# A change to a kernel

A Trainium2 kernel in raw Bass. Each change is traced through the code before it is run; then its result is given, and at the end why.

## The inputs

The reference program's inputs, by name, type and shape:

~~~text
x: float32 [32, 100, 256]
ctx_1024: float32 [32, 361, 256]
L0_xattn_Wq: float32 [256, 256]
L0_xattn_bq: float32 [256]
L0_xattn_Wk: float32 [256, 256]
L0_xattn_bk: float32 [256]
L0_xattn_Wv: float32 [256, 256]
L0_xattn_bv: float32 [256]
L0_xattn_gamma: float32 [256]
L0_xattn_beta: float32 [256]
L0_ffn_ln_g: float32 [256]
L0_ffn_ln_b: float32 [256]
L0_ffn_rW: float32 [256, 8]
L0_ffn_rb: float32 [8]
L0_ffn_W1: float32 [8, 256, 512]
L0_ffn_b1: float32 [8, 512]
L0_ffn_W2: float32 [8, 512, 256]
L0_ffn_b2: float32 [8, 256]
~~~

## The kernel

This version passes the check below. Parts that the changes do not touch are left out, as marked.

~~~python
import concourse.bass as bass
from concourse import mybir
from contextlib import ExitStack
FP32 = mybir.dt.float32
BF16 = mybir.dt.bfloat16
I32 = mybir.dt.int32
U32 = mybir.dt.uint32
ALU = mybir.AluOpType
ACT = mybir.ActivationFunctionType
AXIS = mybir.AxisListType
B, Q, D = 32, 100, 256
KEYS = 361
H, DH = 16, 16
E, HF = 8, 512
EPS = 1e-5
KT = 3
KPAD = KT * 128
# ... lines 18 to 22 left out
G = 4
# ... lines 24 to 32 left out
NT = (2 * B * Q + E * 127) // 128
ROW = D + 2
CH = 16
EARLY = 20
LATE = B - EARLY
GROUPS = [slice(0, EARLY), slice(EARLY, B)]
NF = (2 * EARLY * Q - E * 127 + 127) // 128
TILES = [slice(0, NF), slice(NF, NT)]
LOOP = (NF // 4, (NT - 9) // 4)
LOOSE = 24
# ... lines 43 to 46 left out
        self.index = turn * 3 + c if c or isinstance(turn, int) else turn * 3
        self.slot = c % 3
        self.turn = turn + c // 3 if c // 3 else turn
        self.known = isinstance(turn, int)
# ... lines 51 to 54 left out
        self.known = isinstance(turn, int)
        self.base, self.c = turn, c
        self.index = turn * 4 + c if c or self.known else turn * 4
        self.slot = c % 2
        self.ring = c % 4
        self.pair = turn * 2 + c // 2 if c // 2 or self.known else turn * 2
        self.turn = turn + c // 4 if c // 4 else turn
    def later(self, n):
        return Tile(self.base, self.c + n)
def after(eng, sem, value):
    if isinstance(value, int) and value <= 0:
        return
    eng.wait_ge(sem, value)
# ... lines 68 to 101 left out
    before = [o for o in others if o[0] < at(name, here)]
# ... lines 103 to 114 left out
def build(nc, x, ctx_t, wq_t, bq, wk_t, bk, wv_t, bv, gamma, beta, ln_g, ln_b, rw, rb, w1, b1, w2, b2,
          ident_d, route_c, zscr, zf_d, odd_d, out):
    es = ExitStack()
    with es:
        def sem(name):
            return es.enter_context(nc.semaphore(name))
        def sb(stack, name, shape, dt=FP32):
            return stack.enter_context(nc.sbuf_tensor(name, shape, dt))
        def pb(stack, name, shape, dt=FP32):
            return stack.enter_context(nc.psum_tensor(name, shape, dt))
        stack_words = 3 * H * KPAD // 2
        stack_x = sb(es, "stack_x", [128, stack_words + B * D])
# ... lines 127 to 129 left out
        w2_s = stack_x[:, w2_at:w2_at + E * 4 * D].rearrange("p (e c f) -> p e c f", e=E, c=4)
        logits = sb(es, "logits", [Q, B, E])
# ... lines 132 to 139 left out
        w1_s = sb(es, "w1_s", [128, 2, E, HF])
# ... lines 141 to 147 left out
        w1_loaded = sem("w1_loaded")
# ... lines 149 to 153 left out
        x2_stored = sem("x2_stored")
# ... lines 155 to 170 left out
        ln0_all = sb(es, "ln0", [Q, 100])
# ... lines 172 to 175 left out
        choice = sb(es, "choice", [Q, 2, B, E], BF16)
        wq2 = sb(es, "wq2", [Q, B, 2])
        te_i = sb(es, "te_i", [Q, NT], I32)
        count, full, thr, off, rest, step_to = (sb(es, name, [Q, E]) for name in ("count", "full", "thr", "off", "rest", "step_to"))
        count_i = sb(es, "count_i", [Q, 2, E], I32)
# ... lines 181 to 189 stand in the diff
            v_raw[0:Q].rearrange("q n d -> q (n d)"), (LATE, LATE, LATE, 2 * B, 4 * B, 2 * B, 2 * B, (NT - NF) * E, NT - NF))
        pr, high, big = ([per_expert(t) for t in pair] for pair in ((pr0, pr1), (big00, big01), (big10, big11)))
        picks = [per_expert(t.bitcast(BF16)) for t in (picks0, picks1)]
        col = [[col00, col10, col20], [col01, col11, col21]]
# ... lines 194 to 199 left out
        lane_early, tile_hot0 = carve(k_dead, (2 * EARLY * 128, 2 * EARLY * NF))
# ... lines 201 to 207 left out
        b2_s = ct[:].rearrange("p a c k -> p (a c k)")[:, 0:E * D].rearrange("p (e f) -> p e f", e=E)
# ... lines 209 to 211 left out
        route_step, exp_ready, picks_ready, sums_done, sums_read = (sem(k) for k in ("route_step", "exp_ready", "picks_ready", "sums_done", "sums_read"))
        exp_asked, sum_const, lane_ready, lanes_early, lanes_late = (sem(k) for k in ("exp_asked", "sum_const", "lane_ready", "lanes_early", "lanes_late"))
        tile_hot_ready, number_ready, query_ready, picked_done, tiles_known = (
            sem(k) for k in ("tile_hot_ready", "number_ready", "query_ready", "picked_done", "tiles_known"))
# ... lines 216 to 224 left out
        def sum_constants(dve):
            v = nc.vector
            dve.wait_ge(cst_loaded, 16)
            v.memset(ones, 1.0).then_inc(sum_const, 1)
            v.tensor_scalar(earlier, lanes[:, 0:Q], query, None, ALU.is_ge).then_inc(sum_const, 1)
        def ask_exponentials(dve, group):
            v, part = nc.vector, GROUPS[group]
            route(dve, v.tensor_reduce(col[group][0], logits[:, part], AXIS.X, ALU.max))
            v.tensor_tensor(big[group], logits[:, part], over_e(col[group][0]), ALU.subtract).then_inc(exp_asked, 1)
# ... lines 234 to 263 left out
        def store_gates(sp, group):
            part = GROUPS[group]
            sp.wait_ge(gates_ready, 2 * group + 2)
            sp.dma_start(zf_d[part, :, D:ROW].rearrange("b q c -> q b c"), wq2[:, part]).then_inc(gates_stored, 16)
        def sum_choices(pe, bank, group):
            n = GROUPS[group].stop - GROUPS[group].start
            pe.wait_ge(sum_const, 2)
            pe.wait_ge(picks_ready, 2 * group + 2)
            nc.tensor.matmul(bank[0:Q, 0:(n + 1) * E], earlier, picks[group].rearrange("q b e -> q (b e)"), start=True, stop=False)
            for b in range(n):
                last = nc.tensor.matmul(bank[0:Q, (b + 1) * E:(n + 1) * E], ones, over_b(picks[group][:, b], n - b),
                                        start=False, stop=(b == n - 1))
            last.then_inc(sums_done, 1)
# ... lines 277 to 302 left out
        def early_places(dve, bank):
            v = nc.vector
            rows = sum_rows(bank, 0, EARLY)
            v.tensor_copy(base[:, 0:EARLY], rows).then_inc(sums_read, 1)
            route(dve, v.tensor_tensor(high[0], rows, over_b(thr[:], EARLY), ALU.is_ge))
            route(dve, v.tensor_tensor(val[0], rows, over_b(off[:], EARLY), ALU.add))
            v.scalar_tensor_tensor(val[0], high[0], FAR, val[0], ALU.mult, ALU.add).then_inc(sums_read, 1)
            dve.wait_ge(sums_read, 2)
        def late_ends(dve, bank):
            v = nc.vector
            dve.wait_ge(sums_done, 2)
            v.tensor_tensor(base[:, EARLY:], sum_rows(bank, 0, LATE), over_b(count[:], LATE), ALU.add).then_inc(route_step, 1)
# ... lines 315 to 360 left out
        def tile_experts(dve, group):
# ... lines 362 to 375 left out
            v.tensor_scalar(te_i[:, sl], te[group], float(E - 1), None, ALU.min).then_inc(tiles_known, 1)
            dve.wait_ge(tiles_known, group + 1)
        att = ExitStack()
        with att:
            w_qkv = sb(att, "w_qkv", [128, 3, 2, D])
# ... lines 381 to 383 left out
            bv_s = sb(att, "bv_s", [128, D])
            row_c = [sb(att, f"row_c{k}", [Q, D]) for k in range(2)]
            drow = sb(att, "drow", [Q, D])
            dt_s = sb(att, "dt_s", [128, 2, Q])
            q_part = sb(att, "q_part", [128, 3, 3, 2, QPAD], BF16)
            q_rest = sb(att, "q_rest", [128, 2, Q])
# ... lines 390 to 396 stand in the diff
            m_part = sb(att, "m_part", [3 * H, Q], BF16)
            ident_bf = sb(att, "ident_bf", [Q, Q], BF16)
            zt_s = sb(att, "zt_s", [128, G * Q])
            den = sb(att, "den", [Q, H])
            rden = sb(att, "rden", [Q, H])
            zn = sb(att, "zn", [Q, H, DH])
            z_in = sb(att, "z_in", [Q, 3, D])
            u = sb(att, "u", [Q, D])
            y = sb(att, "y", [Q, D])
            xb = sb(att, "xb", [Q, D])
            nmean = sb(att, "nmean", [Q, 1])
# ... lines 408 to 410 left out
            td = sb(att, "td", [Q, D])
            st6 = sb(att, "st6", [Q, 6])
            mv = sb(att, "mv", [Q, 2])
            var = sb(att, "var", [Q, 1])
            var2 = sb(att, "var2", [Q, 2])
            rstd = sb(att, "rstd", [Q, 1])
            rstd2 = sb(att, "rstd2", [Q, 2])
# ... lines 418 to 422 left out
            zft = sb(att, "zft", [128, 2 * Q])
            s_row = [pb(att, f"s_row{k}", [128, 512]) for k in range(2)]
            s_t = [pb(att, f"s_t{k}", [128, 512]) for k in range(2)]
            pj = [pb(att, f"pj{k}", [128, 512]) for k in range(2)]
            zt = pb(att, "zt", [128, 512])
# ... lines 428 to 439 left out
            v01_biased, v2_biased, v_neg_ready, v_ready = sem("v01_biased"), sem("v2_biased"), sem("v_neg_ready"), sem("v_ready")
            s_row_done, max_done = sem("s_row_done"), sem("max_done")
            m_split, mt_done, m_copied = sem("m_split"), sem("mt_done"), sem("m_copied")
            s_t_done, exp_done, p_ready, pv_done = sem("s_t_done"), sem("exp_done"), sem("p_ready"), sem("pv_done")
            zt_copied, zrow_done, z_step = sem("zt_copied"), sem("zrow_done"), sem("z_step")
            zf_stored = [sem(f"zf_stored{k}") for k in range(3)]
            var_ready, var2_ready, rstd_ready, rstd2_ready = sem("var_ready"), sem("var2_ready"), sem("rstd_ready"), sem("rstd2_ready")
            u_ready, nb_ready, nb2_ready, gain_ready = sem("u_ready"), sem("nb_ready"), sem("nb2_ready"), sem("gain_ready")
# ... lines 448 to 453 left out
            ys, idx0, idx1, slot_c, second = carve(idx_at, (2 * D, NT, NT, NT, NT))
            ys = ys.rearrange("p (s d) -> p s d", s=2)
            idx_t = [idx0, idx1]
# ... lines 457 to 463 stand in the diff
            idx_s = sb(att, "idx_s", [128, 2], U32)
            gate = sb(att, "gate", [128, 4])
            b1_k = sb(att, "b1_k", [128, 2, 4])
# ... lines 467 to 471 left out
            gate_ready, y_biased, down_done, y_ready = (sem(k) for k in ("gate_ready", "y_biased", "down_done", "y_ready"))
            w1_copied = sem("w1_copied")
            zeros = stack_x[:, stack_words:stack_words + 640]
# ... lines 475 to 485 left out
            def _(sp):
# ... lines 487 to 492 left out
                sp.dma_start(bv_s[:], bv.unsqueeze(0).broadcast_to([128, D])).then_inc(v_const, 16)
# ... lines 494 to 500 left out
                def later_loads():
                    for dst, src in zip(row_c, (gamma, beta)):
                        sp.dma_start(dst[:], src.unsqueeze(0).broadcast_to([Q, D])).then_inc(tail_const, 16)
                    sp.dma_start(b1_s[:], b1).then_inc(b1_loaded, 16)
                def iteration(turn, i):
                    if isinstance(turn, int) and i == -1:
                        later_loads()
                    for s in range(NG):
# ... lines 509 to 515 left out
                        for d in due(turn, i, s, -1, "SP", "zin"):
                            sp.wait_ge(z_stored[d.slot], 16 * d.turn + 16)
                            rows = zscr[d.slot].rearrange("h q w -> (h q w)").rearrange("(r n) -> r n", n=D)
                            sp.dma_start(z_in[:, d.slot], rows).then_inc(z_loaded[d.slot], 16)
# ... lines 520 to 539 left out
                        for f in due(turn, i, s, -3, "SP", "zf"):
                            sp.wait_ge(zf_ready, f.index + 1)
                            sp.dma_start(zf_d[f.index, :, 0:D], zf_s[:, f.slot]).then_inc(zf_stored[f.slot], 16)
# ... lines 543 to 556 left out
            def _(pool):
# ... lines 558 to 576 left out
                def gather(k):
# ... lines 578 to 594 left out
                def first_gathers():
                    for k in range(3):
                        pool.wait_ge(q_stacked[k], STACK_LOADS * len(range(k, B, 3)))
                        pool.wait_ge(zf_stored[k], 16 * len(range(k, LOOSE, 3)))
# ... lines 599 to 616 left out
                def iteration(turn, i):
# ... lines 618 to 621 left out
                    if isinstance(turn, int) and i == 27:
                        pool.wait_ge(x2_stored, 16 * LOOSE)
                        g.memset(zeros, 0.0).then_inc(zeros_ready, 1)
                    for s in range(NG):
# ... lines 626 to 631 left out
                        for e in due(turn, i, s, -2, "POOL", "xb"):
                            after(pool, y_step, 2 * e.index)
                            g.tensor_tensor(xb[:], x_all[:, e.index, :], row_c[1][:], ALU.add).then_inc(xbeta_ready, 1)
# ... lines 635 to 640 left out
                        for e in due(turn, i, s, -2, "POOL", "y"):
# ... lines 642 to 645 left out
                            g.tensor_tensor(y[:], y[:], xb[:], ALU.add).then_inc(y_step, 1)
                        for e in due(turn, i, s, -2, "POOL", "rstd2"):
                            pool.wait_ge(var2_ready, 3 * e.index + 3)
                            g.tensor_tensor(rstd2[:], var2[:], half[:], ALU.pow).then_inc(rstd2_ready, 1)
                            pool.wait_ge(rstd2_ready, e.index + 1)
                            g.tensor_tensor(nb2[:], nmean[:].broadcast_to([Q, 2]), rstd2[:], ALU.mult).then_inc(nb2_ready, 1)
                            g.tensor_tensor(gain[:], rstd2[:, 0:1], unit[:], ALU.add).then_inc(gain_ready, 1)
# ... lines 653 to 663 left out
                        for e in due(turn, i, s, -2, "POOL", "u"):
# ... lines 665 to 667 left out
                            g.tensor_tensor(u[:], z_in[:, e.slot, :], td[:], ALU.add).then_inc(u_ready, 1)
                        for e in due(turn, i, s, -2, "POOL", "rstd"):
                            pool.wait_ge(var_ready, 2 * e.index + 2)
                            g.tensor_tensor(rstd[:], var[:], half[:, 0:1], ALU.pow).then_inc(rstd_ready, 1)
                            pool.wait_ge(rstd_ready, e.index + 1)
                            g.tensor_tensor(nb[:], nmean[:], rstd[:], ALU.mult).then_inc(nb_ready, 1)
# ... lines 674 to 678 left out
                pool.wait_ge(x2_late, 16 * (B - LOOSE))
# ... lines 680 to 689 left out
            def _(pe):
# ... lines 691 to 693 left out
                def wait_bank_free(users, name, n):
                    other, index = occupant_before(users, name, n)
                    if other in ("v0", "v1"):
                        pe.wait_ge(v01_biased, index + 1)
# ... lines 698 to 715 left out
                def project_keys(a, t):
# ... lines 717 to 721 left out
                    for c in range(2):
                        last = nc.tensor.matmul(pj[1][:, 0:KEYS], wk_s[:, c, t * 128:t * 128 + 128],
                                                ct[:, a.slot, c, 0:KEYS], start=(c == 0), stop=(c == 1))
                    last.then_inc(k_done, 1)
                def transpose_rows(a):
# ... lines 727 to 730 left out
                    for c in range(2):
                        last = nc.tensor.transpose(pj[0][:, c * Q:c * Q + Q], drow[:, c * 128:c * 128 + 128], ident[0:Q, 0:Q])
                    last.then_inc(dt_done, 1)
                def project_queries(a):
                    pe.wait_ge(dt_copied, a.index + 1)
                    wait_bank_free(pj_low, "q", a)
                    for t in range(2):
                        for c in range(2):
                            last = nc.tensor.matmul(pj[0][:, t * Q:t * Q + Q], wq_s[:, c, t * 128:t * 128 + 128],
                                                    dt_s[:, c, :], start=(c == 0), stop=(c == 1))
                    last.then_inc(q_done, 1)
                def project_values(b, kt):
                    if b.known and b.index == 0:
# ... lines 744 to 751 stand in the diff
                    for c in range(2):
                        last = nc.tensor.matmul(bank[:, kt % 2 * D:kt % 2 * D + D], ct[:, b.slot, c, kt * 128:kt * 128 + 128],
                                                wv_s[:, c, :], start=(c == 0), stop=(c == 1))
                    if kt > 0:
                        last.then_inc((v01_done, v2_done)[kt - 1], 1)
# ... lines 757 to 767 left out
                def max_transposed(b):
# ... lines 769 to 772 left out
                    nc.tensor.matmul(tr[0:3 * H, 0:Q], m_rows[:], ident_bf[:], start=True, stop=True).then_inc(mt_done, 1)
                def scores(b, g):
# ... lines 775 to 778 left out
                    for j in range(4):
                        h = 4 * (g // KT) + j
                        last = nc.tensor.matmul(s_t[g % 2][:, j * Q:j * Q + Q], k_stack[:, b.slot, h, kt * 128:kt * 128 + 128],
                                                q_stack[:, b.slot, h, 0:Q], start=True, stop=True)
                    last.then_inc(s_t_done, 1)
                def values(b, quad):
# ... lines 785 to 787 left out
                    pe.wait_ge(p_ready, G * b.index + quad + 1)
                    for kt in range(KT):
                        n = LAST if kt == KT - 1 else 128
                        for j in range(4):
                            last = nc.tensor.matmul(zt[32 * j:32 * j + 32, quad * Q:quad * Q + Q], v_aug[0:n, b.slot, kt * H + 4 * quad + j, :],
                                                    p_t[0:n, quad % 2, kt, j * Q:j * Q + Q], start=(kt == 0), stop=(kt == KT - 1))
                    last.then_inc(pv_done, 1)
                def z_rows(d):
                    pe.wait_ge(zt_copied, d.index + 1)
                    wait_bank_free(tr_users, "z", d)
                    for grp in range(G):
                        last = nc.tensor.transpose(tr[0:Q, grp * 128:grp * 128 + 128], zt_s[:, grp * Q:grp * Q + Q], ident[:])
                    last.then_inc(zrow_done, 1)
                def zf_transposed(f):
                    pe.wait_ge(zf_ready, f.index + 1)
                    wait_bank_free(tr_users, "zft", f)
                    for c in range(2):
                        last = nc.tensor.transpose(tr[:, c * Q:c * Q + Q], zf_s[:, f.slot, c * 128:c * 128 + 128], ident[0:Q, 0:Q])
                    last.then_inc(zft_done, 1)
                def router(f):
# ... lines 808 to 810 left out
                    wait_bank_free(tr_users, "router", f)
                    for c in range(2):
                        last = nc.tensor.matmul(tr[0:Q, 256:256 + E], zft[:, c * Q:c * Q + Q], rw_s[:, c, :], start=(c == 0), stop=(c == 1))
                    last.then_inc(logits_done, 1)
                def pick_slots(group):
                    n, wide = (EARLY, B)[group], 2 * (TILES[group].stop - TILES[group].start)
                    if group == 0:
                        pe.wait_ge(v2_biased, B)
                        pe.wait_ge(lanes_early, 4)
# ... lines 820 to 823 left out
                    for c in range(2):
                        for b in range(n):
                            hot = lane_early[:, c, b] if b < EARLY else lane_late[:, c, b - EARLY]
                            last = nc.tensor.matmul(pick_bank[group][:, 0:wide], hot, picked[group][:, c, b].rearrange("q a t -> q (a t)"),
                                                    start=(c == 0 and b == 0), stop=(c == 1 and b == n - 1))
                    last.then_inc(picked_done, 1)
                def rows_transposed(k):
                    pe.wait_ge(gathered[k.ring], 16 * k.turn + 16)
                    after(pe, zgt_copied, k.index)
                    for c in range(2):
                        last = nc.tensor.transpose(p_zt[:, c * 128:c * 128 + 128], zg[:, k.ring, c * 128:c * 128 + 128], ident[:])
                    last.then_inc(zgt_done, 1)
                def expert(k):
                    return pe.value_load(te_i[0:1, bass.ds(k.index, 1)], min_val=0, max_val=E - 1)
                def up(k):
                    pe.wait_ge(w1_copied, k.index + 1)
                    pe.wait_ge(zgt_copied, k.index + 1)
                    after(pe, gelu_done, 4 * (k.index - 1))
                    for j in range(4):
                        for c in range(2):
                            last = nc.tensor.matmul(p_h[k.slot][:, j * 128:j * 128 + 128],
                                                    w1_k[k.slot][:, c * HF + j * 128:c * HF + j * 128 + 128],
# ... lines 846 to 855 stand in the diff
                    if not k.known or k.index + 2 < NT:
                        rows_transposed(k.later(2))
                    if k.known and k.index == NF - 1:
                        pe.wait_ge(tiles_known, 2)
# ... lines 860 to 862 left out
                def first_rows():
                    pe.wait_ge(max_done, H * B)
                    pe.wait_ge(v01_biased, B)
                    pe.wait_ge(tiles_known, 1)
# ... lines 867 to 872 left out
                def iteration(turn, i):
                    for s in range(NG):
# ... lines 875 to 896 left out
                        for f in due(turn, i, s, -3, "PE", "zft"):
                            zf_transposed(f)
                        for a in due(turn, i, s, 3, "PE", "q"):
                            project_queries(a)
                        for b in due(turn, i, s, 1, "PE", "max"):
# ... lines 902 to 904 left out
                        if isinstance(turn, int) and (i, s) == (-2, 6):
                            pe.wait_ge(route_const, 64)
                            for c in range(2):
# ... lines 908 to 914 stand in the diff
                            sum_choices(pe, sum_bank[1], 1)
                        for group in range(2):
                            if at(f"picks{group}"):
                                pick_slots(group)
                        if at("rows"):
# ... lines 920 to 925 left out
            def _(act):
                def rows_copied(a):
                    act.wait_ge(dt_done, a.index + 1)
                    after(act, q_done, a.index)
                    nc.scalar.activation(dt_s[:, :, :].rearrange("p c k -> p (c k)"), pj[0][:, 0:2 * Q], ACT.Copy).then_inc(dt_copied, 1)
# ... lines 931 to 956 left out
                def normalised(b, dst, ready):
                    nc.scalar.activation(dst[:], x_all[:, b.index, :], ACT.Identity, bias=nb0[:, bass.ds(b.index, 1)],
                                         scale=rstd0[:, bass.ds(b.index, 1)]).then_inc(ready, 1)
                def normalise_u(b):
                    act.wait_ge(nb_ready, b.index + 1)
                    after(act, x2_step, b.index)
                    nc.scalar.activation(y[:], u[:], ACT.Identity, bias=nb[:], scale=rstd[:]).then_inc(y_normalised, 1)
                def normalise_y(b):
                    act.wait_ge(nb2_ready, b.index + 1)
                    act.wait_ge(gain_ready, b.index + 1)
                    after(act, zft_done, b.index - 2)
                    after(act, zf_stored[b.slot], 16 * b.turn)
                    nc.scalar.activation(zf_s[:, b.slot], y[:], ACT.Identity, bias=nb2[:, 1:2], scale=rstd2[:, 1:2]).then_inc(zf_ready, 1)
                    nc.scalar.activation(x_all[:, b.index, :], y[:], ACT.Identity, bias=nb2[:, 0:1], scale=gain[:]).then_inc(x2_step, 1)
                def load_w2(e):
                    act.dma_start(w2_s[:, e], w2[e].rearrange("(c p) f -> p c f", p=128)).then_inc(w2_loaded, 16)
# ... lines 973 to 1001 stand in the diff
                    nc.scalar.activation(zgt[:, k.slot, 0:128], p_zt[:, 0:128], ACT.Identity, bias=lnb_c[:, 0:1], scale=lng_c[:, 0:1])
                    nc.scalar.activation(zgt[:, k.slot, 128:256], p_zt[:, 128:256], ACT.Identity, bias=lnb_c[:, 1:2], scale=lng_c[:, 1:2]).then_inc(zgt_copied, 1)
                def gelu(k):
                    act.wait_ge(up_done, k.index + 1)
                    act.wait_ge(b1_ready, k.index + 1)
                    after(act, down_done, k.index - 1)
                    for j in range(4):
                        nc.scalar.activation(hidt[:, k.slot, j * 128:j * 128 + 128], p_h[k.slot][:, j * 128:j * 128 + 128], ACT.Gelu,
# ... lines 1010 to 1028 left out
                act.wait_ge(k_const, 32)
                def iteration(turn, i):
                    if isinstance(turn, int) and i == -3:
                        act.wait_ge(q_const, 48)
# ... lines 1033 to 1042 stand in the diff
                        for k in (2, 3):
                            act.dma_start(x_all[:, X_LOADS[k], :], xv[:, X_LOADS[k], :]).then_inc(x_loaded[k], 16)
                    for s in range(NG):
# ... lines 1046 to 1051 stand in the diff
                        for a in due(turn, i, s, 3, "ACT", "drow"):
                            if a.known and a.index == 0:
                                act.wait_ge(nb0_ready, 1)
                            after(act, dt_done, a.index)
# ... lines 1056 to 1060 left out
                        for f in due(turn, i, s, -3, "ACT", "zft"):
                            act.wait_ge(zft_done, f.index + 1)
                            nc.scalar.activation(zft[:], tr[:, 0:2 * Q], ACT.Copy).then_inc(zft_copied, 1)
# ... lines 1064 to 1069 left out
                        for b in due(turn, i, s, 1, "ACT", "max"):
# ... lines 1071 to 1074 left out
                            nc.scalar.activation(m_part[:], tr[0:3 * H, 0:Q], ACT.Copy).then_inc(m_copied, 1)
# ... lines 1076 to 1078 left out
                        for b in due(turn, i, s, 1, "ACT", "m_high"):
                            act.wait_ge(max_done, H * b.index + H)
# ... lines 1081 to 1084 left out
                        for d in due(turn, i, s, -1, "ACT", "zt"):
                            act.wait_ge(pv_done, G * d.index + G)
                            after(act, zrow_done, d.index)
                            nc.scalar.activation(zt_s[:], zt[:, 0:G * Q], ACT.Copy).then_inc(zt_copied, 1)
# ... lines 1089 to 1118 left out
            def _(dve):
# ... lines 1120 to 1156 left out
                def values_biased(b, last):
# ... lines 1158 to 1162 left out
                    else:
                        dve.wait_ge(v01_done, b.index + 1)
                        bias2 = bv_s[:, :].unsqueeze(1).broadcast_to([128, 2, D])
                        v.tensor_tensor(v_raw[:, 0:2 * H, :].rearrange("p (t h) d -> p t (h d)", t=2), pj[1][:, :].rearrange("p (t n) -> p t n", t=2),
                                        bias2, ALU.add).then_inc(v01_biased, 1)
                def values_cleaned(b):
                    dve.wait_ge(v2_biased, b.index + 1)
                    dve.wait_ge(v01_biased, b.index + 1)
                    v.tensor_scalar(v_neg[:], v_raw[:], 0.0, None, ALU.min).then_inc(v_neg_ready, 1)
                def values_merged(b):
                    after(dve, pv_done, G * (b.index - 2))
                    dve.wait_ge(v_neg_ready, b.index + 1)
                    v.scalar_tensor_tensor(v_aug[:, b.slot, :, 0:DH], v_raw[:], 0.0, v_neg[:], ALU.max, ALU.add).then_inc(v_ready, 1)
                def row_max(b, h):
                    dve.wait_ge(s_row_done, H * b.index + h + 1)
                    if h == 0:
                        after(dve, m_split, M_STEPS * (b.index - 3) + 2)
                    v.tensor_reduce(negmax[:, b.slot, h:h + 1], s_row[h % 2][0:Q, 0:KEYS], AXIS.X, ALU.max, negate=True).then_inc(max_done, 1)
                def guard(b, quad):
                    dve.wait_ge(exp_done, NG * b.index + KT * quad + KT)
# ... lines 1183 to 1190 left out
                def z_normalised(b):
# ... lines 1192 to 1195 left out
                    v.tensor_tensor(zn[:], heads[:, :, 0:DH], rden[:].unsqueeze(2).broadcast_to([Q, H, DH]),
# ... lines 1197 to 1201 left out
                        dve.wait_ge(y_step, 2 * b.index + 2)
                    v.bn_stats(st6[:], (u, y)[nth][:]).then_inc(stats_done, 1)
                def aggregate(b, nth):
                    v.bn_aggr(mv[:], st6[:]).then_inc(aggregated, 1)
                def variance(b, nth):
                    dve.wait_ge(aggregated, 2 * b.index + nth + 1)
                    if nth == 0:
                        v.tensor_scalar(nmean[:], mv[:, 0:1], -1.0, None, ALU.mult).then_inc(var_ready, 1)
                        v.tensor_scalar(var[:], mv[:, 1:2], EPS, None, ALU.add).then_inc(var_ready, 1)
                    else:
                        v.tensor_scalar(nmean[:], mv[:, 0:1], -1.0, None, ALU.mult).then_inc(var2_ready, 1)
                        v.tensor_scalar(var2[:, 0:1], mv[:, 1:2], EPS, None, ALU.add).then_inc(var2_ready, 1)
                        v.tensor_scalar(var2[:, 1:2], mv[:, 1:2], 1.0 + EPS, EPS * EPS, ALU.mult, ALU.add).then_inc(var2_ready, 1)
                def add_logits(b):
                    dve.wait_ge(logits_done, b.index + 1)
                    v.tensor_tensor(logits[:, b.index, :], tr[0:Q, 256:256 + E], rb_s[:], ALU.add).then_inc(logits_ready, 1)
                def lanes_hot(m):
                    c, part = m // 2, slice(m % 2 * EARLY // 2, (m % 2 + 1) * EARLY // 2)
                    wide = [Q, EARLY // 2, 128]
                    v.tensor_tensor(lane_early[:, c, part], lanes.unsqueeze(1).broadcast_to(wide),
                                    lane[0][:, c, part].unsqueeze(2).broadcast_to(wide), ALU.is_equal).then_inc(lanes_early, 1)
                def lanes_hot_late(c):
                    wide = [Q, LATE, 128]
                    v.tensor_tensor(lane_late[:, c], lanes.unsqueeze(1).broadcast_to(wide),
                                    lane[1][:, c, EARLY:].unsqueeze(2).broadcast_to(wide), ALU.is_equal).then_inc(lanes_late, 1)
# ... lines 1227 to 1242 left out
                def to_gather(k):
                    v.tensor_scalar(idx_g[:, k.ring:k.ring + 1], idx_t[0][:, bass.ds(k.index, 1)], 0.0, None, ALU.add).then_inc(idx_g_ready, 1)
                def gating(k):
                    dve.wait_ge(zgt_done, k.index + 1)
                    v.tensor_tensor(zg[:, k.ring, D + 1:D + 2], zg[:, k.ring, D + 1:D + 2], zg[:, k.ring, D:D + 1], ALU.subtract).then_inc(gate_ready, 1)
# ... lines 1248 to 1250 left out
                def weights(k):
                    e = dve.value_load(te_i[0:1, bass.ds(k.index, 1)], min_val=0, max_val=E - 1)
                    after(dve, up_done, k.index - 1)
                    v.tensor_scalar(w1_k[k.slot].rearrange("p (c f) -> p c f", c=2), w1_s[:, :, bass.ds(e, 1), :].rearrange("p c e f -> p c (e f)"),
                                    1.0, None, ALU.mult).then_inc(w1_copied, 1)
                    after(dve, gelu_done, 4 * (k.index - 1))
                    v.tensor_scalar(b1_k[:, k.slot], b1_s[:, bass.ds(e, 1), :].rearrange("p e f -> p (e f)"), 0.0, None, ALU.add).then_inc(b1_ready, 1)
                def result(k):
                    e = dve.value_load(te_i[0:1, bass.ds(k.index, 1)], min_val=0, max_val=E - 1)
                    after(dve, scattered[k.slot], 16 * k.pair)
# ... lines 1261 to 1267 stand in the diff
                    if not k.known or k.index >= 1:
                        result(k.later(-1))
                    if not k.known or k.index + 2 < NT:
                        weights(k.later(2))
                        gating(k.later(2))
                    if not k.known or k.index + 6 < NF or NF - 3 < k.index < NT - 6:
                        to_gather(k.later(6))
                    if k.known and k.index == NF - 3:
                        for n in range(4):
# ... lines 1277 to 1283 stand in the diff
                    weights(Tile(0, 1))
                    for c in range(2):
                        gating(Tile(0, c))
                        to_gather(Tile(0, c + 4))
                def iteration(turn, i):
                    for s in range(NG):
                        at = moment(turn, i, s)
                        firsts, seconds = (due(turn, i, s, -2, "DVE", name) for name in ("var", "var2"))
# ... lines 1292 to 1312 left out
                        if isinstance(turn, int) and (i, s) == (-1, 0):
# ... lines 1314 to 1316 left out
                            dve.wait_ge(shift_done, 1)
                            v.tensor_tensor(rb_s[:], rb_s[:], tr[0:Q, 0:E], ALU.add).then_inc(rb_shifted, 1)
                        if at("sum_const"):
# ... lines 1320 to 1326 stand in the diff
                            dve.wait_ge(logits_ready, B)
                            ask_exponentials(dve, 1)
                        for group in range(2):
# ... lines 1330 to 1371 left out
                        if at("tiles"):
# ... lines 1373 to 1411 left out
                    if isinstance(turn, int) and i == 1:
# ... lines 1413 to 1418 left out
PE_PLACE = {"v0": 1, "v1": 2, "v2": 0, "k0": 5, "k1": 10, "dt": 2, "q": 6, "z": 7, "zft": 3, "router": 6, "max": 12}
ACT_PLACE = {"drow": 1, "k0": 6, "k1": 11, "dt": 3, "q": 8, "q_mid": 9, "k_mid": 13, "zt": 5, "zft": 4, "td": 5, "u": 6, "y": 14, "max": 11, "m_high": 8, "m_mid": 10}
DVE_PLACE = {"stats": 4, "var": 5, "stats2": 9, "var2": 12, "v2": 0, "v01": 1, "v": 9, "logits": 6, "z": 7, "v_aug": 9}
# ... lines 1422 to 1437 stand in the diff
    import concourse.bacc as bacc
    from concourse.bass_utils import run_bass_kernel_spmd
    def lay(w):
        return np.ascontiguousarray(np.asarray(w).T.reshape(2, 128, D).transpose(1, 0, 2))
    order = np.arange(D).reshape(8, 2, DH).transpose(1, 2, 0).reshape(-1)
# ... lines 1443 to 1459 left out
    args["zscr"] = nc.dram_tensor("zscr", [3, H, Q, DH], FP32, kind="Internal").ap()
# ... lines 1461 to 1466 left out
~~~

## The check

Each version is built for the chip and then run in the instruction-level simulator with its race detector on. The run must end, and the outputs must be finite and agree with the reference within bounds. A version can fail by a data race, a semaphore race, a deadlock, NaN or inf, wrong values, a read of memory that it has not written, or a refusal by the build. The simulator fills memory that was never written with NaN and refuses most reads of bytes that still belong to an earlier tile. The race detector takes semaphore waits and drains, with what follows from them, as order. Queue order serves between TensorE's matmuls and transposes, except in the row-tile case below; on another engine it does not order a compute instruction's write after an earlier compute instruction's read, whatever the distance. It also counts as data races, when nothing orders them, two engines on one PSUM bank and 32-partition quadrant, reads included; two matmuls from different row tiles of one tiling mode into one bank and quadrant; and two Pool instructions in which different Q7 cores both read or both write the same 16 partitions, the cores being counted from each operand's start partition. A wait on an engine's compute instruction covers its earlier compute instructions. Most reads of SBUF or PSUM bytes last written under another tensor's name are refused, padding included.

## Change 1, to the kernel above

~~~diff
--- before.py
+++ after.py
@@ -181,9 +181,10 @@
         ends = [[sb(es, f"ends{g}{k}", [Q, 4 + E]) for k in range(2)] for g in range(2)]
         def slot_words(slot):
             return stack_x[0:Q, slot * H * KPAD // 2:(slot + 1) * H * KPAD // 2]
-        dead_x = stack_x[0:Q, stack_words + 16 * D:stack_words + 24 * D]
+        v_aug = sb(es, "v_aug", [128, 3, KT * H, 32])
+        dead_v = v_aug[0:Q, 2].rearrange("q n w -> q (n w)")
         pr0, big00, big10, picks0, col00, col10, col20, loc0, loc_i0, lane0, tile_of0, past0, te0 = carve(
-            dead_x, (EARLY * E, EARLY * E, EARLY * E, (EARLY + 1) * E // 2, EARLY, EARLY, EARLY, 2 * EARLY, 4 * EARLY, 2 * EARLY, 2 * EARLY, NF * E, NF))
+            dead_v, (EARLY * E, EARLY * E, EARLY * E, (EARLY + 1) * E // 2, EARLY, EARLY, EARLY, 2 * EARLY, 4 * EARLY, 2 * EARLY, 2 * EARLY, NF * E, NF))
         picked_words = 2 * B * (NT - NF)
         _, pr1, big01, big11, picks1, val1, big1 = carve(slot_words(1), (picked_words, LATE * E, LATE * E, LATE * E, (LATE + 1) * E // 2, B * E, B * E))
         col01, col11, col21, loc1, loc_i1, lane1, tile_of1, past1, te1 = carve(
@@ -390,7 +391,6 @@
             pad_col = sb(att, "pad_col", [128, 2], BF16)
             q_stack = sb(att, "q_stack", [128, 3, H, QPAD], BF16)
             v_neg = sb(att, "v_neg", [128, KT * H, DH])
-            v_aug = sb(att, "v_aug", [128, 3, KT * H, 32])
             negmax = sb(att, "negmax", [Q, 3, H])
             m_rows = sb(att, "m_rows", [Q, 3 * H], BF16)
             m_rest = sb(att, "m_rest", [Q, H])
@@ -457,7 +457,7 @@
             zg = q_part[:].rearrange("p a s t k -> p (a s t k)")[:, 0:2 * 4 * ROW].bitcast(FP32).rearrange("p (r w) -> p r w", r=4)
             zgt = w_qkv[:, 0].rearrange("p c d -> p (c d)").rearrange("p (s n) -> p s n", s=2)
             hidt = w_qkv[:, 1:3].rearrange("p a c d -> p (a c d)").rearrange("p (s n) -> p s n", s=2)
-            p_h, p_y, p_zt = s_row, pj[0], pj[1]
+            p_h, p_y, p_zt = s_row, (pj[0], zt), pj[1]
             sum_bank, pick_bank = (pj[1], s_t[0]), (pj[0], s_t[1])
             w1_k = [v_aug[:, k].rearrange("p n w -> p (n w)")[:, 0:2 * HF] for k in (2, 0)]
             idx_g = sb(att, "idx_g", [128, 4], U32)
@@ -744,8 +744,6 @@
                         pe.wait_ge(v_const, 32)
                     if kt == 0:
                         wait_bank_free(pj_high, "v0", b)
-                        if b.known and b.index == B - 1:
-                            pe.wait_ge(sums_read, 2)
                     if kt == 2:
                         wait_bank_free(pj_low, "v2", b)
                     bank = pj[1 - kt // 2]
@@ -846,10 +844,12 @@
                                                     zgt[:, k.slot, c * 128:c * 128 + 128], start=(c == 0), stop=(c == 1))
                     last.then_inc(up_done, 1)
                 def down(k, e):
-                    after(pe, y_biased, k.index)
+                    after(pe, y_biased, k.index - 1)
+                    if k.known and k.index == 1:
+                        pe.wait_ge(zt_copied, B)
                     for c in range(4):
                         pe.wait_ge(gelu_done, 4 * k.index + c + 1)
-                        last = nc.tensor.matmul(p_y[:, 0:D], hidt[:, k.slot, c * 128:c * 128 + 128], w2_s[:, bass.ds(e, 1), c, :].rearrange("p e f -> p (e f)"),
+                        last = nc.tensor.matmul(p_y[k.slot][:, 0:D], hidt[:, k.slot, c * 128:c * 128 + 128], w2_s[:, bass.ds(e, 1), c, :].rearrange("p e f -> p (e f)"),
                                                 start=(c == 0), stop=(c == 3))
                     last.then_inc(down_done, 1)
                 def tile_step(k):
@@ -908,7 +908,7 @@
                                 last = nc.tensor.matmul(tr[0:Q, 0:E], lnb_c[:, c:c + 1].broadcast_to([128, Q]), rw_in[:, c], start=(c == 0), stop=(c == 1))
                             last.then_inc(shift_done, 1)
                         if at("sum0"):
-                            pe.wait_ge(v01_biased, B - 1)
+                            pe.wait_ge(v01_biased, B)
                             sum_choices(pe, sum_bank[0], 0)
                         if at("sum1"):
                             pe.wait_ge(exp_done, NG * B)
@@ -973,29 +973,22 @@
                 def load_weights(i):
                     if i == 27:
                         act.dma_start(w1_s[:, :, E - 1, :], w1[E - 1].rearrange("(c p) f -> p c f", p=128)).then_inc(w1_loaded, 16)
-                        act.wait_ge(x2_stored, 16 * LOOSE)
-                        load_w2(3)
-                    if i == 28:
+                    if i == 29:
                         act.wait_ge(zeros_ready, 1)
                         act.dma_start(odd_d.rearrange("b q d -> (b q d)").rearrange("(p r n) -> p r n", p=128, n=640),
                                       zeros.unsqueeze(1).broadcast_to([128, B * Q * D // (128 * 640), 640])).then_inc(odd_zeroed, 16)
-                        load_w2(4)
-                    if i == 29:
-                        load_w2(5)
                     if i == 30:
+                        act.wait_ge(x2_stored, 16 * LOOSE)
+                        for e in range(3, E):
+                            load_w2(e)
+                    if i == 31:
                         act.wait_ge(odd_zeroed, 16)
-                        load_w2(2)
-                    if i == 31:
                         act.wait_ge(s_t_done, NG * (B - 2))
-                        for e in (0, 1):
+                        for e in range(3):
                             load_w2(e)
                         act.wait_ge(v01_done, B)
                         act.wait_ge(v2_done, B)
                         act.dma_start(b2_s, b2.unsqueeze(0).broadcast_to([128, E, D])).then_inc(w2_loaded, 16)
-                        act.wait_ge(tiles_known, 1)
-                        act.wait_ge(lanes_early, 4)
-                        for e in (6, 7):
-                            load_w2(e)
                 def affine(k):
                     act.wait_ge(zgt_done, k.index + 1)
                     after(act, up_done, k.index - 1)
@@ -1033,10 +1026,6 @@
                         nc.scalar.activation(ident_bf[:], ident[0:Q, 0:Q], ACT.Copy).then_inc(ident_ready, 1)
                     if isinstance(turn, int) and i in (1, 4):
                         act.wait_ge(nb0_ready, {1: 2, 4: 3}[i])
-                    if not isinstance(turn, int) and i % 3 == 1:
-                        e = turn - 2
-                        act.dma_start(w1_s[:, :, bass.ds(e, 1), :].rearrange("p c e f -> p c (e f)"),
-                                      w1[bass.ds(e, 1)].rearrange("e (c p) f -> p c (e f)", p=128)).then_inc(w1_loaded, 16)
                     if isinstance(turn, int) and i in WEIGHT_LOADS:
                         load_weights(i)
                     if isinstance(turn, int) and i == -1:
@@ -1046,6 +1035,9 @@
                         at = moment(turn, i, s)
                         for a in due(turn, i, s, 3, "ACT", "q"):
                             queries_high(a)
+                        if not isinstance(turn, int) and i < 2 and s == 5:
+                            act.dma_start(w1_s[:, i, bass.ds(turn - 2, 1), :].rearrange("p e f -> p (e f)"),
+                                          w1[bass.ds(turn - 2, 1), i * 128:i * 128 + 128, :].rearrange("e p f -> p (e f)")).then_inc(w1_loaded, 16)
                         n, g = lagging(turn, i, s, SCORES_LAG)
                         if n.valid():
                             exponentials(n, g)
@@ -1261,7 +1253,7 @@
                     v.tensor_scalar(idx_s[:, k.slot:k.slot + 1], idx_t[1][:, bass.ds(k.index, 1)], 0.0, None, ALU.add).then_inc(idx_s_ready, 1)
                     dve.wait_ge(down_done, k.index + 1)
                     dve.wait_ge(idx_s_ready, k.index + 1)
-                    v.tensor_tensor(ys[:, k.slot], p_y[:, 0:D], b2_s[:, bass.ds(e, 1), :].rearrange("p e f -> p (e f)"), ALU.add).then_inc(y_biased, 1)
+                    v.tensor_tensor(ys[:, k.slot], p_y[k.slot][:, 0:D], b2_s[:, bass.ds(e, 1), :].rearrange("p e f -> p (e f)"), ALU.add).then_inc(y_biased, 1)
                     dve.wait_ge(y_biased, k.index + 1)
                     v.tensor_scalar(ys[:, k.slot], ys[:, k.slot], gate[:, k.ring:k.ring + 1], None, ALU.mult).then_inc(y_ready, 1)
                 def tile_step(k):
@@ -1277,7 +1269,7 @@
                             to_gather(Tile(0, NF + n))
                 def first_tiles():
                     dve.wait_ge(w2_loaded, N_W2)
-                    dve.wait_ge(w1_loaded, 16 * E)
+                    dve.wait_ge(w1_loaded, 16 * (2 * E - 1))
                     dve.wait_ge(pv_done, G * (B - 1))
                     dve.wait_ge(b1_loaded, 16)
                     weights(Tile(0, 0))
@@ -1320,7 +1312,7 @@
                             sum_constants(dve)
                         if at("ask0"):
                             dve.wait_ge(logits_ready, EARLY)
-                            dve.wait_ge(x2_stored, 16 * LOOSE)
+                            dve.wait_ge(pv_done, G * (B - 2))
                             ask_exponentials(dve, 0)
                         if at("ask1"):
                             dve.wait_ge(s_t_done, NG * B)
@@ -1422,16 +1414,16 @@
 POOL_PLACE = {"u": 2, "k_low": 13, "rstd": 3, "y": 4, "q_low": 10, "rstd2": 13, "t": 13, "k_rest": 12, "q_rest": 6, "m_rest": 9, "m_low": 11, "xb": 3}
 SP_PLACE = {"zf": 1, "ctx": 5, "q": 10, "k": 11, "zout": 3, "max": 6, "zin": 10}
 PLACE = {"PE": PE_PLACE, "ACT": ACT_PLACE, "DVE": DVE_PLACE, "POOL": POOL_PLACE, "SP": SP_PLACE}
-ROUTE_PLACE = {"sum_const": 326, "ask0": 324, "exp0": 326, "prob0": 328, "choose00": 331, "choose01": 337, "gates0": 345, "store0": 349, "sum0": 351,
-               "ends0": 353, "places0": 354, "taken0": 355, "split0": 357, "lanes00": 361, "lanes01": 363, "lanes02": 367, "lanes03": 368,
-               "hot00": 359, "hot01": 360, "number00": 364, "number01": 365, "query00": 364, "query01": 365, "experts0": 372, "picks0": 371, "index0": 373,
-               "gather": 374, "rows": 385, "affine": 385, "tiles": 386, "gelu": 387,
-               "ask1": 418, "exp1": 419, "prob1": 420, "choose10": 421, "choose11": 424, "sum1": 426, "gates1": 427, "store1": 429, "ends1": 430, "places1": 432,
-               "taken1": 434, "split1": 436, "hot10": 438, "hot11": 439, "hot12": 441, "hot13": 442, "query10": 439, "query11": 440, "query12": 442, "query13": 443,
-               "lanes10": 440, "lanes11": 443, "experts1": 445, "picks1": 447, "index1": 449}
-TILE_PLACE = [388 + 3 * k for k in range(NF)]
-WEIGHT_LOADS = range(27, 32)
-TAIL = {"PE": {"z": 8, "zft": 5, "router": 7}, "ACT": {"td": 15, "u": 8, "y": 10, "zft": 5}, "DVE": {"z": 8, "stats": 5, "var": 7, "stats2": 8, "logits": 9}, "POOL": {"u": 3, "rstd": 4, "xb": 2, "y": 7, "rstd2": 12}, "SP": {"zout": 9, "zf": 3}}
+ROUTE_PLACE = {"sum_const": 326, "ask0": 369, "exp0": 369, "prob0": 370, "choose00": 372, "choose01": 373, "sum0": 374,
+               "ends0": 376, "places0": 377, "taken0": 378, "split0": 379, "hot00": 379, "hot01": 379, "number00": 380, "number01": 380, "query00": 380, "query01": 380,
+               "lanes00": 381, "lanes01": 382, "lanes02": 383, "lanes03": 384, "gates0": 385, "store0": 385, "picks0": 386, "experts0": 386, "index0": 387,
+               "gather": 388, "rows": 391, "affine": 391, "tiles": 391, "gelu": 391,
+               "ask1": 404, "exp1": 405, "prob1": 406, "choose10": 407, "choose11": 409, "sum1": 411, "gates1": 411, "store1": 413, "ends1": 413, "places1": 414,
+               "taken1": 415, "split1": 416, "hot10": 417, "hot11": 418, "hot12": 419, "hot13": 420, "query10": 418, "query11": 419, "query12": 420, "query13": 421,
+               "lanes10": 421, "lanes11": 422, "experts1": 423, "picks1": 423, "index1": 425}
+TILE_PLACE = [393 + 2 * k for k in range(NF)]
+WEIGHT_LOADS = (27, 29, 30, 31)
+TAIL = {"PE": {"z": 8, "zft": -6, "router": -5}, "ACT": {"td": 8, "u": 2, "y": 5, "zft": -6}, "DVE": {"z": 8, "stats": 0, "var": 1, "stats2": 3, "var2": 4, "logits": -5}, "POOL": {"u": -1, "rstd": 1, "xb": 0, "y": 2, "rstd2": 4}, "SP": {"zout": 8, "zin": 9, "zf": -7}}
 START = {"PE": {"k0": 0, "k1": 1}, "ACT": {"k0": 0, "drow": 1, "k1": 1, "dt": 2, "q": 3, "k_mid": 3, "q_mid": 3}, "DVE": {}, "POOL": {"k_rest": 5, "k_low": 7}, "SP": {}}
 def kernel(**inputs):
     import numpy as np
~~~

### Trace

1. Hunks in order.
- Group 0's routing scratch moves from `stack_x` (`dead_x`) to `v_aug[0:Q, 2]`, and `v_aug` moves from `att` to `es`.
- `p_y` becomes the pair `(pj[0], zt)`.
- The `sums_read` wait before the last v0 goes.
- `down` waits on `y_biased` at `k.index - 1`, and tile 1 waits on `zt_copied`.
- `sum0` waits on `v01_biased` at B.
- `load_weights` is regrouped, and the w1 loads of the loop are split in two.
- `result` reads `p_y[k.slot]`; `first_tiles` wants `16 * (2 * E - 1)`.
- `ask0` waits on `pv_done` instead of `x2_stored`.
- The tables ROUTE_PLACE, TILE_PLACE, WEIGHT_LOADS and TAIL change.

2. Size of the carve. NF = (4000 - 1016 + 127) // 128 = 24. The words are 480 + 84 + 60 + 40 + 80 + 40 + 40 + 192 + 24 = 1040. A `v_aug` slot has 48 * 32 = 1536 words, so it fits. `v_aug` was live beside everything in `es` before, so the move adds no space.

3. Is slot 2 of `v_aug` free when `ask0` writes it? Slot 2 is last used by batch 29, since 29 % 3 = 2. `dve.wait_ge(pv_done, G * (B - 2))` is 120, which is batches 0 to 29. Place 369 is iteration 30, step 9. ACT's `zt` for batch 29 waits on the same products at iteration 30, step 5, so PE reaches them without needing `ask0`. This closes on that wait.

4. Does `w1_k[0]`, which is `v_aug[:, 2]` words 0 to 1023, overwrite live scratch? `weights(Tile(0, 0))` comes at place 391. `tile_experts` for group 0 at 386 ends with `dve.wait_ge(tiles_known, group + 1)`, which covers DVE's earlier reads, among them `lanes_hot` up to 384. PE's reads of `picks[0]` precede `sums_done`, which the later sums depend on. `te_i`, `wq2` and `choice` are separate tensors. `lane[1]` is carved for group 1 and indexed from EARLY, so group 1 does not need `lane0` there. The engine and inputs of `gates0`, now at 385 after `places0`, are left out. `places0` overwrites `high[0]`, that is `big00`, while the columns `col[0]` keep their place. The printed lines show no clash.

5. The w2 loads. `stack_words` = 9216 and `dead_x` was words 13312 to 15359. Experts 6 and 7 were held back by `tiles_known` and `lanes_early`, which fits w2 at words 7168 to 15359. Experts 3 to 7 then cover x rows 4 to 23, and `x2_stored` at 16 * 24 covers those. Expert 2 covers `zeros`, and `odd_zeroed` is waited on before it. Experts 0 and 1 lie in slot 2 of the key stack; `s_t_done` at NG * 30 covers batch 29. The removed waits protected `dead_x`, which no longer exists. The count is 5 + 3 + 1 = 9 increments, as before (3, 4, 5, 2, 0, 1, b2, 6, 7).

6. The w1 loads. The old loop gave one load per turn, seven in all, plus expert 7: 8 * 16. The new one gives two per turn (i = 0 and 1), 14 + 1 = 15, and 2 * E - 1 = 15. Source and target of each half are both [128, 512]. The wait takes the full total, so no partial count is trusted.

7. The `p_y` pair. Tile k reuses the bank of tile k - 2, whose read is `y_biased` number k - 1, exactly the new value. Tile 0 waits on nothing and tile 2 waits on 1; a symbolic tile keeps its parity through `c % 2`. In `zt`, ACT's copy of batch 31 is number 32, so `zt_copied` at B is the last read; it comes at place 389, ahead of tile 1 at 395. In `pj[0]`, `index0` reads the picks on DVE before `w1_copied`, and `down(0)` follows from that through `up` and `gelu`.

8. Bank `pj[1]`. Batch 31's v0 and v1 must be read before `sum0`: `pe.wait_ge(v01_biased, B)` does it. The old `B - 1` wait at place 351 could only work if values run one iteration ahead, so batch 31 is projected in iteration 30, before 374. The removed `sums_read` wait guarded the opposite order. `first_rows` still waits on `tiles_known`, which follows the reads of the sums.

9. TAIL for batch 31, in absolute places: z 392, zout 392, zin 393, td 392, POOL u 395, stats 396, var 397, rstd 397, ACT u 398, POOL y 398, stats2 399, var2 400, rstd2 400, ACT y 401, PE zft 402, ACT zft 402, router 403, logits 403, `ask1` 404. The chain never steps back.

10. Ties with batch 30. rstd2 of 30 falls at 397 with rstd of 31; POOL's printed order has `rstd2` first, which fits `nmean`. ACT y of 30 is at 398 with u of 31, and u needs `x2_step` 31 from that y. The order of those two blocks is left out; the reverse order would hang.

11. PE router of 30 is at 402 together with zft of 31, both in `tr`. With the router first, ACT's unguarded write of `zft` is safe, since `zft_done` comes after that router on PE. DVE's read of `tr` in `add_logits(30)` must still precede zft of 31. `zf_ready` reaches back only to DVE's place 400, so the order must come from `wait_bank_free`. That uses `o[0] < at(name, here)`, and whether `at` separates blocks within one step is left out. If it gives bare places, the router is missed and a bank conflict follows.

12. Late places. Tile 21 is at 435, after `index1` at 425; tile 23 is at 439, after `experts1` at 423. Both waits have earlier producers.

13. Weighing. Counts, overlays and bank reuse agree with the printed waits. The riskiest new access is `weights(0)` over the routing scratch, closed by the `tiles_known` wait in `tile_experts`. What remains is the tie in `tr` at 402, a possible bank race, and the ACT tie at 398, a possible hang. Neither is shown by printed lines, and the tail is packed consistently with the printed block order on POOL. The forecast is a pass, with a data race as the main alternative.

Verdict before the run: it passes the check (chance of passing: 57 in 100).

### Result

The version failed with a data race.

~~~text
RaceCondition: Single-core race (core 0)
WRITE(nmean) without proper synchronization with prior op READ(nmean) which is Pool instruction #478, but this WRITE is only synchronized with Pool instructions through #475.
Prior Instruction I-1087 :  PL TensorTensor wait:S[rstd2_ready]>=30 out=[dt.float32@nb2_set:[[2, 100], [1, 2]]] in=[dt.float32@nmean_set:[[1, 100], [0, 2]], dt.float32@rstd2_set:[[2, 100], [1, 2]]] op=AluOpType.mult  update:S[nb2_ready]++1
Current Instruction I-9347 : DVE TensorScalarPtr wait:S[aggregated]>=61 out=[dt.float32@nmean_set:[[1, 100], [1, 1]]] in=[dt.float32@mv_set:[[2, 100], [1, 1]], -1] op0=AluOpType.mult reverse0=False op1=AluOpType.bypass reverse1=False apply_transpose=False is_tensor_scalar_addr=False is_scalar_tensor_tensor=False is_tensor_tensor_scan=False negate_second_output=False  update:S[var_ready]++1
~~~

## Trying a fix

The write waits for `aggregated` 61 = 2 * 30 + 0 + 1: it is `variance(30, 0)` on DVE. The prior read, Pool #478, waits for `rstd2_ready` 30: it is the `nb2` product of batch 29. Before the change Pool's `u` of 30 stood at 384 + 2 = 386, behind `rstd2` of 29 at 372 + 13 = 385, so `u_ready` likely carried that read to DVE. The new TAIL entry `"u": -1` evidently serves batch 30 too, putting it at 383, with `xb` at 384. Then #475 is likely `u`, #476 `xb`, #477 the power, #478 the read. A repair can order the first `nmean` write behind the previous batch's `nb2`. A wait on `nb2_ready` in `variance` does so and keeps the packed tail; `variance(b, 1)` already follows `nb` through `y_step`.

~~~diff
--- before.py
+++ after.py
@@ -1199,4 +1199,5 @@
                     dve.wait_ge(aggregated, 2 * b.index + nth + 1)
                     if nth == 0:
+                        after(dve, nb2_ready, b.index)
                         v.tensor_scalar(nmean[:], mv[:, 0:1], -1.0, None, ALU.mult).then_inc(var_ready, 1)
                         v.tensor_scalar(var[:], mv[:, 1:2], EPS, None, ALU.add).then_inc(var_ready, 1)
~~~

For batch 30 the wait asks for 30, which the named read supplies. Pool runs `rstd2` of 29 before `rstd` of 30 in step 385, and DVE has issued `var2` of 29 at 384, so no cycle is visible. Later increments depend on later DVE work. The remaining risk is what this race hid: ACT's `u` of 30 against `y` of 29 at 386, and `tr` at 390, whose block order is left out. Chance of passing: 62 in 100.

The patched version passed the check.

The pass confirms that the missing order lay between `nb2` of one batch and the next first write of `nmean`; the patched version was not run on a chip. It does not confirm that `u` of 30 stood at 383 or which instructions #475 to #477 are: those rest on left-out lines. The 386 given for `u` of 30 before the change does not fit a TAIL that serves batch 30: the old entry `"u": 3` puts it at 387, which is still behind 385. The patch cures the fault and keeps the packed tail. It gives up an overlap of that write with Pool's read.

## Why change 1 failed

The check says that a wait on an engine's compute instruction covers its earlier compute instructions; it does not cover its later ones. Before the change, this rule protected `nmean` with no wait of its own: each `u` was issued behind the previous batch's `nb2` product, so the statistics of `u` followed that product too. That these statistics wait for `u_ready` is inferred, since those lines are left out.

The Trainium skill's architecture overview calls unsynchronised concurrent access to the same memory by independent engines a real hazard: on a chip, batch 29 could take batch 30's mean (not run).

The trace in hindsight. Step 10 had the clue and asked the wrong question. It wrote "rstd2 of 30 falls at 397 with rstd of 31; POOL's printed order has `rstd2` first, which fits `nmean`". That orders two Pool instructions; the writer of `nmean` is DVE's `variance`, waiting only on `aggregated`. Step 9's own numbers, `u` at 395 and `var` at 397, already put `u` ahead of that `rstd2`, so nothing behind `u_ready` could cover the read. "The chain never steps back" checked one batch only. Step 13 then named `weights(0)` as the riskiest access and left only the ties open, so its forecast missed `nmean`.

If the tail begins at batch 30, as the message suggests, the ties of steps 10 and 11 do not stand between 30 and 31. They move to 29 and 30, where ACT's `y` of 29 meets `u` of 30 at 386 and PE's `router` of 29 meets `zft` of 30 at 390. The patched version leaves those lines unchanged and passes, so neither the feared hang nor the `tr` conflict shows in the check.

To carry over. When an instruction moves earlier in its engine's order, a wait on it no longer covers the instructions that it now precedes. Check every buffer that such a wait protected, also across the boundary between two placements, and find what orders each rewrite after the previous read.
